# Deeper lookahead in the expert pipeline: more row-tile transposes in flight, a longer ring of activated hidden tiles, and second matmuls issued further behind the first

A Trainium2 kernel in raw Bass, reviewed for correctness before it was run.

## The reference

~~~python
import numpy as np
import jax
import jax.numpy as jnp
def _softmax(x, axis=-1):
    return jax.nn.softmax(x, axis=axis)
def _gelu(x):
    return jax.nn.gelu(x, approximate=True)
def _silu(x):
    return jax.nn.silu(x)
def _sigmoid(x):
    return jax.nn.sigmoid(x)
def _layernorm(x, axis=-1, eps=1e-05):
    m = jnp.mean(x, axis=axis, keepdims=True)
    v = jnp.var(x, axis=axis, keepdims=True)
    return (x - m) / jnp.sqrt(v + eps)
def _scatter_add(tgt, idx, src, axis=0):
    return tgt.at[idx].add(src)
def _segment_sum(src, seg, n):
    return jax.ops.segment_sum(src, seg, n)
kernel_name = 'mk_macaron_d1_jaxref_r8_f735e7'
def setup_inputs(seed: int=0):
    np.random.seed(seed)
    _w = jnp.asarray
    def _L0_attn_setup():
        import jax, jax.numpy as jnp
        import numpy as np
        D_MODEL = 128
        N_HEADS = 16
        D_HEAD = D_MODEL // N_HEADS
        EPS = 1e-06
        B, N = (1, 256)
        def _phi(x):
            return jax.nn.elu(x) + 1.0
        def _split_heads(y, b, n):
            return y.reshape(b, n, N_HEADS, D_HEAD).transpose(0, 2, 1, 3)
        key = jax.random.key(seed)
        ks = jax.random.split(key, 10)
        s = 1.0 / np.sqrt(D_MODEL)
        return {'x': jax.random.normal(ks[0], (B, N, D_MODEL), dtype=jnp.float32), 'mask': jnp.tril(jnp.ones((N, N), dtype=bool)), 'Wq': jax.random.normal(ks[1], (D_MODEL, D_MODEL), dtype=jnp.float32) * s, 'bq': jax.random.normal(ks[2], (D_MODEL,), dtype=jnp.float32) * s, 'Wk': jax.random.normal(ks[3], (D_MODEL, D_MODEL), dtype=jnp.float32) * s, 'bk': jax.random.normal(ks[4], (D_MODEL,), dtype=jnp.float32) * s, 'Wv': jax.random.normal(ks[5], (D_MODEL, D_MODEL), dtype=jnp.float32) * s, 'bv': jax.random.normal(ks[6], (D_MODEL,), dtype=jnp.float32) * s, 'Wo': jax.random.normal(ks[7], (D_MODEL, D_MODEL), dtype=jnp.float32) * s, 'bo': jax.random.normal(ks[8], (D_MODEL,), dtype=jnp.float32) * s}
    _L0_attn_in = _L0_attn_setup()
    def _L0_ffn_setup():
        import jax, jax.numpy as jnp
        import numpy as np
        NUM_EXPERTS = 8
        TOP_K = 2
        B, S, D, DF = (4, 256, 128, 512)
        key = jax.random.key(seed)
        ks = jax.random.split(key, 5)
        scale_in = 1.0 / np.sqrt(D)
        scale_ff = 1.0 / np.sqrt(DF)
        return {'x': jax.random.normal(ks[0], (B, S, D), dtype=jnp.float32), 'Wg': jax.random.normal(ks[1], (D, NUM_EXPERTS), dtype=jnp.float32) * scale_in, 'W1': jax.random.normal(ks[2], (NUM_EXPERTS, D, DF), dtype=jnp.float32) * scale_in, 'b1': jnp.zeros((NUM_EXPERTS, DF), dtype=jnp.float32), 'W2': jax.random.normal(ks[3], (NUM_EXPERTS, DF, D), dtype=jnp.float32) * scale_ff, 'b2': jnp.zeros((NUM_EXPERTS, D), dtype=jnp.float32)}
    _L0_ffn_in = _L0_ffn_setup()
    _d = {'L0_attn_x': _L0_attn_in['x'], 'L0_attn_mask': _L0_attn_in['mask'], 'L0_attn_Wq': _L0_attn_in['Wq'], 'L0_attn_bq': _L0_attn_in['bq'], 'L0_attn_Wk': _L0_attn_in['Wk'], 'L0_attn_bk': _L0_attn_in['bk'], 'L0_attn_Wv': _L0_attn_in['Wv'], 'L0_attn_bv': _L0_attn_in['bv'], 'L0_attn_Wo': _L0_attn_in['Wo'], 'L0_attn_bo': _L0_attn_in['bo'], 'L0_ffn_Wg': _L0_ffn_in['Wg'], 'L0_ffn_W1': _L0_ffn_in['W1'], 'L0_ffn_b1': _L0_ffn_in['b1'], 'L0_ffn_W2': _L0_ffn_in['W2'], 'L0_ffn_b2': _L0_ffn_in['b2']}
    _x0 = _d['L0_attn_x']
    _d['L0_attn_x'] = jax.random.normal(jax.random.fold_in(jax.random.key(seed), 1), (1, 2048, 128), dtype=_x0.dtype)
    del _x0
    return _d
def reference(L0_attn_x, L0_attn_mask, L0_attn_Wq, L0_attn_bq, L0_attn_Wk, L0_attn_bk, L0_attn_Wv, L0_attn_bv, L0_attn_Wo, L0_attn_bo, L0_ffn_Wg, L0_ffn_W1, L0_ffn_b1, L0_ffn_W2, L0_ffn_b2):
    def _L0_attn_ref(x, mask, Wq, bq, Wk, bk, Wv, bv, Wo, bo):
        import jax, jax.numpy as jnp
        import numpy as np
        D_MODEL = 128
        N_HEADS = 16
        D_HEAD = D_MODEL // N_HEADS
        EPS = 1e-06
        B, N = (1, 256)
        def _phi(x):
            return jax.nn.elu(x) + 1.0
        def _split_heads(y, b, n):
            return y.reshape(b, n, N_HEADS, D_HEAD).transpose(0, 2, 1, 3)
        b, n, _ = x.shape
        q = _phi(_split_heads(x @ Wq.T + bq, b, n))
        k = _phi(_split_heads(x @ Wk.T + bk, b, n))
        v = _split_heads(x @ Wv.T + bv, b, n)
        kv = jnp.einsum('bhnd,bhne->bhnde', k, v)
        kv_prefix = jnp.cumsum(kv, axis=2)
        k_prefix = jnp.cumsum(k, axis=2)
        numer = jnp.einsum('bhnd,bhnde->bhne', q, kv_prefix)
        denom = jnp.einsum('bhnd,bhnd->bhn', q, k_prefix)[..., None]
        out_heads = numer / (denom + EPS)
        merged = out_heads.transpose(0, 2, 1, 3).reshape(b, n, D_MODEL)
        return merged @ Wo.T + bo
    def _L0_ffn_ref(x, Wg, W1, b1, W2, b2):
        import jax, jax.numpy as jnp
        import numpy as np
        NUM_EXPERTS = 8
        TOP_K = 2
        B, S, D, DF = (4, 256, 128, 512)
        gate_logits = jnp.einsum('bsd,de->bse', x, Wg)
        top_w, top_i = jax.lax.top_k(gate_logits, TOP_K)
        top_w = jax.nn.softmax(top_w.astype(jnp.float32), axis=-1).astype(x.dtype)
        onehot = jax.nn.one_hot(top_i, NUM_EXPERTS, dtype=x.dtype)
        w_per_expert = jnp.einsum('bske,bsk->bse', onehot, top_w)
        results = jnp.zeros_like(x)
        for i in range(NUM_EXPERTS):
            h = jax.nn.gelu(jnp.einsum('bsd,df->bsf', x, W1[i]) + b1[i])
            out_i = jnp.einsum('bsf,fd->bsd', h, W2[i]) + b2[i]
            results = results + w_per_expert[..., i:i + 1] * out_i
        return results
    x = L0_attn_x
    x = x + 0.5 * _L0_ffn_ref(_layernorm(x, axis=-1), L0_ffn_Wg, L0_ffn_W1, L0_ffn_b1, L0_ffn_W2, L0_ffn_b2)
    x = x + _L0_attn_ref(_layernorm(x, axis=-1), L0_attn_mask, L0_attn_Wq, L0_attn_bq, L0_attn_Wk, L0_attn_bk, L0_attn_Wv, L0_attn_bv, L0_attn_Wo, L0_attn_bo)
    x = x + 0.5 * _L0_ffn_ref(_layernorm(x, axis=-1), L0_ffn_Wg, L0_ffn_W1, L0_ffn_b1, L0_ffn_W2, L0_ffn_b2)
    return x
_drawn_inputs = setup_inputs
def setup_inputs(seed=0):
    import zlib
    import numpy as np
    out = dict(_drawn_inputs(seed))
    spreads = {'L0_ffn_b1': (0.0, 0.1), 'L0_ffn_b2': (0.0, 0.1)}
    factors = {'L0_attn_bq': 22.089, 'L0_attn_bk': 26.072, 'L0_attn_Wq': 3.116}
    for name, (base, spread) in spreads.items():
        noise = np.random.default_rng([zlib.crc32(name.encode()), seed]).standard_normal(out[name].shape)
        drawn = base * np.exp(spread * noise) if base else spread * noise
        out[name] = jnp.asarray(drawn.astype(out[name].dtype))
    for name, factor in factors.items():
        out[name] = (out[name] * factor).astype(out[name].dtype)
    return out
~~~

## The kernel before

This version passed the check below.

Parts that the change does not touch are left out, as marked.

~~~python
from contextlib import ExitStack
import concourse.bass as bass
from concourse import mybir
F32 = mybir.dt.float32
F32R = mybir.dt.float32r
BF16 = mybir.dt.bfloat16
I32 = mybir.dt.int32
U32 = mybir.dt.uint32
ALU = mybir.AluOpType
ACT = mybir.ActivationFunctionType
AX = mybir.AxisListType
P = 128
RING = 3
def at_least(eng, sem, value):
    if isinstance(value, int) and value <= 0:
        return
    eng.wait_ge(sem, value)
def macaron_kernel(nc, x_d, xT_d, Wa, ba, Wg, W1b, W2, b2, out_d):
    D, T = xT_d.shape
    E, DF = W2.shape[0], W2.shape[1]
    H, DH = 16, D // 16
    NT = T // P
    FC = DF // P
    TOPK = 2
    NL = TOPK * T // P
    NS = NL + E - 1
    QD = 3 * D
    VE = DH + 1
    LN_EPS, ATT_EPS = 1e-5, 1e-6
    CH = 4
    WARM_GATE = (4, 5)
    ACT_NORMS = 10
    WARM_COUNTS, WARM_HOTS, WARM_INVERSE, WARM_EXPERTS, WARM_PREFIX = 8, 4, 4, 8, 8
    NC = NT // CH
    KT = TOPK * NT
    HOTS = ((0, 8), (8, 15), (15, 22))
    ACT_HOTS = ((22, 27), (27, 32))
    GATHERS = 6
    WEIGHTS = 6
    PLACES = 2
    ITEM_STEPS = 21
    assert D == P and NS % RING == 0 and GATHERS % RING == 0 and WEIGHTS % RING == 0 and T & (T - 1) == 0
    with ExitStack() as ctx:
        def sb(name, shape, dt=F32):
            return ctx.enter_context(nc.sbuf_tensor(name, shape, dt))
        def sem(name):
            return ctx.enter_context(nc.semaphore(name))
        banks = ctx.enter_context(nc.psum_tensor("banks", [P, 8, 512], F32))
        ident = sb("ident", [P, P])
        blank = sb("blank", [P, 4 * P], BF16)
        tri = sb("tri", [P, P])
        strict_bf = sb("strict_bf", [P, P], BF16)
        ones_bf = sb("ones_bf", [P, P], BF16)
        per_feature = sb("per_feature", [1, P])
        center = sb("center", [P, P])
        before = sb("before", [P, E, E])
        upto = sb("upto", [P, E, E])
        head_mask = sb("head_mask", [P, VE, H])
        slot_no = sb("slot_no", [P, NS])
        lane_no = sb("lane_no", [P, P], BF16)
        tile_no = sb("tile_no", [P, NT, NL], BF16)
        own_lane = sb("own_lane", [P, TOPK])
        w2 = sb("w2", [P, E * DF])
        w1b = sb("w1b", [P, WEIGHTS, DF + FC])
        b2_blk = sb("b2_blk", [P, CH * P])
        wg = sb("wg", [P, E])
# ... lines 67 to 73 left out
        xnT = rows_sb[:, NT * P:]
        xgT = rows_sb
        neg_mean = sb("neg_mean", [P, NT])
        spread = sb("spread", [P, NT])
# ... lines 78 to 131 left out
        pos_i = sb("pos_i", [P, TOPK * NT], I32)
        hi_i = sb("hi_i", [P, TOPK * NT], I32)
        lo_i = sb("lo_i", [P, TOPK * NT], I32)
        lo_f = sb("lo_f", [P, TOPK * NT])
        off = sb("off", [P, TOPK * NT - ACT_HOTS[0][0], P], BF16)
        warm = sb("warm", [P, 2, 3])
        lo_hot = sb("lo_hot", [P, TOPK * NT, P], BF16)
        hi_hot = sb("hi_hot", [P, TOPK * NT, NL], BF16)
        hi_val = sb("hi_val", [P, TOPK * NT, 2, NL], BF16)
        tile_of = sb("tile_of", [P, NL])
        pair_row = sb("pair_row", [P, NL], I32)
        src_row = sb("src_row", [P, NL], I32)
        top = sb("top", [P, TOPK, NT])
        gap = sb("gap", [P, NT])
        gap_exp = sb("gap_exp", [P, NT])
        gap_den = sb("gap_den", [P, NT])
        half_w = sb("half_w", [P, TOPK, NT])
        h_pre = sb("h_pre", [P, RING, DF])
        h_act = sb("h_act", [P, RING, DF])
        y_back = sb("y_back", [P, TOPK, NT, P])
        xg = y_back[:, :, :, :].rearrange("p k t d -> p (k t) d")
        y_sum = y_back[:, :, :, :].rearrange("p k t d -> p (k t d)")
        diag = sb("diag", [P, NT, P])
        xa = sb("xa", [P, 2, P])
        xaT = sb("xaT", [P, 2, P])
        neg = sb("neg", [P, 2, 2 * P])
        expo = sb("expo", [P, 2, 2 * P])
        qk = sb("qk", [P, 2, 2 * P])
        vx = sb("vx", [P, 2, VE, H])
        qT = sb("qT", [P, 2, P])
        kv = sb("kv", [P, 2, DH, P])
        state = sb("state", [P, H * VE])
        state_raw = sb("state_raw", [P, H * VE])
        prod = sb("prod", [P, VE * P])
        local = sb("local", [P, VE, H])
        nd = sb("nd", [P, VE, H])
        den = sb("den", [P, H])
# ... lines 169 to 171 left out
        xn_rows = [nc.dram_tensor(f"xn_rows{f}", [T, D], F32).ap() for f in range(2)]
        y_rows = [nc.dram_tensor(f"y_rows{f}", [TOPK * T, D], F32).ap() for f in range(2)]
        x_in = [sem(f"x_in{c}") for c in range(NC)]
        wg_in, w2_in, b2_in, attn_in = map(sem, ("wg_in", "w2_in", "b2_in", "attn_in"))
        w1b_in = [sem(f"w1b_in{r}") for r in range(WEIGHTS)]
        experts_ready, expert_w_ready = sem("experts_ready"), sem("expert_w_ready")
        w_all_ready, w_allT_ps, w_allT_sb = map(
# ... lines 179 to 194 left out
        hi_ready = sem("hi_ready")
        inter_ps = sem("inter_ps")
        hot_ready, back_ps, table_ready = sem("hot_ready"), sem("back_ps"), sem("table_ready")
        lo_ready, off_ready, act_hot_ready = sem("lo_ready"), sem("off_ready"), sem("act_hot_ready")
        gap_ready, gap_exp_ready = sem("gap_ready"), sem("gap_exp_ready")
        gathered = [sem(f"gathered{r}") for r in range(GATHERS)]
        scattered = sem("scattered")
        xg_ps, xg_sb, h_ps, h_biased, h_gelu = map(sem, ("xg_ps", "xg_sb", "h_ps", "h_biased", "h_gelu"))
        y_ps, y_sb = map(sem, ("y_ps", "y_sb"))
        y_loaded = [[sem(f"y_loaded{k}_{c}") for c in range(NC)] for k in range(TOPK)]
        xa_sb, xa_ps, xaT_sb, qkv_ps = map(sem, ("xa_sb", "xa_ps", "xaT_sb", "qkv_ps"))
        neg_sb, exp_sb, v_sb, phi_sb = map(sem, ("neg_sb", "exp_sb", "v_sb", "phi_sb"))
        qT_ps, qT_sb, kv_sb, prefix_ps = map(sem, ("qT_ps", "qT_sb", "kv_sb", "prefix_ps"))
        state_ps, state_sb, raw_sb = map(sem, ("state_ps", "state_sb", "raw_sb"))
        prod_sb, local_sb, nd_sb, den_sb, rden_sb = map(sem, ("prod_sb", "local_sb", "nd_sb", "den_sb", "rden_sb"))
        merged_sb, m_ps, mT_sb, proj_ps, x_attn = map(sem, ("merged_sb", "m_ps", "mT_sb", "proj_ps", "x_attn"))
        x_final, out_stored = sem("x_final"), sem("out_stored")
        item_step, tiles_ready, zeroed = sem("item_step"), sem("tiles_ready"), sem("zeroed")
        xg_bank = banks[:, 0, 0:P]
        def y_bank(r): return banks[:, 5 + r, 0:P]
        def h_bank(r): return banks[:, 2 + r, :]
        w_allT_bank = banks[:, 1, 0:P]
        def mix_bank(c): return banks[:, (1, 2, 0, 3)[c], :]
        PARTS = (((0, NT // 2), (NT // 2, NT)), ((0, NT - 2), (NT - 2, NT)))
        def logit_bank(f, k):
            bank, first = (((6, 0), (0, 0)), ((3, H * VE), (0, 0)))[f][k]
            return banks[:, bank, first:first + NT * (E + 1 - f)]
        def parts_done(f, k):
            return len(PARTS[0]) * f + k + 1
        before_bank = banks[:, 7, 0:NT * E]
        count_bank = banks[:, 1, 0:E]
        back_bank = banks[:, 0, 0:2 * NL]
        prefix_bank = banks[:, 0:3, 0:VE // 3 * P]
        qkv_bank = banks[:, 4, 0:QD]
        xa_bank, qT_bank, xn_bank = banks[:, 5, 0:P], banks[:, 5, P:2 * P], banks[:, 4, QD:QD + P]
        def xn_tail_bank(t): return banks[:, (1, 2, 4, 5)[t % 4], 0:P]
        inter_bank = banks[:, 3, 0:H * VE]
        proj_bank, m_bank = banks[:, 6, 0:P], banks[:, 6, P:2 * P]
        state_bank = banks[:, 7, 0:H * VE]
        def uses(r, ring, n):
            return (n - 1 - r) // ring + 1
        block = ctx.enter_context(nc.Block())
        @block.sync
        def _(sp):
# ... lines 239 to 244 left out
            sp.dma_start(bias[:, :], ba).then_inc(attn_in, 16)
            sp.dma_start(w2[:, :].rearrange("p (e n) -> p e n", n=P),
                         W2.rearrange("e (c p) d -> p (e c) d", p=P)).then_inc(w2_in, 16)
            sp.dma_start(b2_blk[:, :], b2).then_inc(b2_in, 16)
            for f in range(2):
                rows = xn_rows[f].rearrange("(p s) d -> p s d", p=P)
                for c in range(NC):
                    if f == 0:
                        sp.wait_ge(xn_ready, min(CH * (c + 1), ACT_NORMS))
                        at_least(sp, xn_pool, CH * (c + 1) - ACT_NORMS)
                    else:
                        sp.wait_ge(xn_ready, ACT_NORMS + CH * (c + 1))
                    sp.dma_start(rows[:, c * CH:(c + 1) * CH, :],
                                 xn[:, c * CH:(c + 1) * CH, :]).then_inc(xn_stored, 16)
                sp.wait_ge(experts_ready, f + 1)
                base = NS * f
                def stage(i, r):
                    e = sp.value_load(expert_i[P - 1:P, bass.ds(i, 1)], min_val=0, max_val=E - 1)
                    at_least(sp, h_ps, base + i - WEIGHTS + 1)
                    at_least(sp, h_biased, base + i - WEIGHTS + 1)
                    sp.dma_start(w1b[:, r, :], W1b[bass.ds(e, 1), :, :].rearrange("a p n -> (a p) n")).then_inc(w1b_in[r], 16)
                for r in range(WEIGHTS):
                    stage(r, r)
                with sp.Fori(1, NS // WEIGHTS) as j:
                    for r in range(WEIGHTS):
                        stage(j * WEIGHTS + r, r)
                for i in range(NS // WEIGHTS * WEIGHTS, NS):
                    stage(i, i % WEIGHTS)
                sp.wait_ge(scattered, 16 * NL * (f + 1))
                back_rows = y_rows[f].rearrange("(k p t) d -> k p t d", k=TOPK, p=P)
                for c in range(NC):
# ... lines 276 to 284 left out
        def _(pool):
# ... lines 286 to 290 left out
            g.affine_select(out=center[:, :], in_=center[:, :], compare_op=ALU.not_equal, fill=1.0 - 1.0 / D, base=0,
                            pattern=[[-1, P]], channel_multiplier=1).then_inc(center_ready, 1)
            g.memset(ident[:, :], 0.0).then_inc(const_step, 1)
            g.memset(tri[:, :], 1.0).then_inc(const_step, 1)
            g.memset(strict_bf[:, :], 1.0).then_inc(const_step, 1)
# ... lines 296 to 306 left out
            flt = dict(allow_small_or_imprecise_dtypes=True)
            g.iota(slot_no[:, :], pattern=[[1, NS]], base=0, channel_multiplier=0, **flt).then_inc(consts, 1)
            g.iota(lane_no[:, :], pattern=[[1, P]], base=0, channel_multiplier=0, **flt).then_inc(consts, 1)
            g.iota(tile_no[:, :, :], pattern=[[1, NT], [0, NL]], base=0, channel_multiplier=0, **flt).then_inc(consts, 1)
            g.iota(own_lane[:, :], pattern=[[P, TOPK]], base=0, channel_multiplier=1, **flt).then_inc(consts, 1)
            g.affine_select(out=tri[:, :], in_=tri[:, :], compare_op=ALU.is_ge, fill=0.0, base=0,
                            pattern=[[1, P]], channel_multiplier=-1).then_inc(consts, 1)
# ... lines 314 to 319 left out
            g.affine_select(out=head_mask[:, :, :], in_=head_mask[:, :, :], compare_op=ALU.is_ge, fill=0.0,
                            base=DH - 1, pattern=[[0, VE], [DH, H]], channel_multiplier=-1).then_inc(consts, 1)
            g.memset(minus_half[:, :], -0.5).then_inc(const_step, 1)
            g.memset(halves_scale[:, :, 0], -0.5).then_inc(const_step, 1)
# ... lines 324 to 333 left out
            def ffn_moves(f):
# ... lines 335 to 337 left out
                for n in range(NL + lag):
                    if n < NL:
                        at_least(pool, xg_ps, NL * f + n - GATHERS + 1)
                        g.indirect_dma_start(
                            out=xg[:, n, :], out_offset=None, in_=xn_rows[f][:, :],
                            in_offset=bass.IndirectOffsetOnAxis(ap=src_row[:, n:n + 1], axis=0),
                        ).then_inc(gathered[n % GATHERS], 16)
                    i = n - lag
                    if i >= 0:
# ... lines 347 to 352 left out
            def reciprocal_root(k):
                a, b = k * CH, (k + 1) * CH
                pool.wait_ge(att_var, min(k, 1) + 1)
                g.tensor_tensor(rstd[:, a:b], var[:, a:b], minus_half[:, a:b], ALU.pow).then_inc(att_rstd, 1)
            ffn_moves(0)
# ... lines 358 to 397 left out
            for i in range(NT):
# ... lines 399 to 403 left out
                if i % 2 == 0:
                    add_bo(i // 2)
                if i > CH and i % CH == 3:
                    ln3_moments(i // CH - 1)
                if i > 2 * CH and i % CH == 1:
                    ln3_roots(i // CH - 2)
                if 0 < i:
# ... lines 411 to 416 left out
        def _(act):
            s = nc.scalar
            def ffn(f):
                if f == 0:
                    act.wait_ge(center_ready, 1)
                    s.activation(warm[:, f, 2:3], eps[:, 0:1], ACT.Sqrt)
                    act.wait_ge(fold_ps, 1)
                    s.copy(wg_mid[:, 0:E], banks[:, 1, 0:E]).then_inc(mid_sb, 1)
                    for t in range(NT):
                        if t % CH == 0:
# ... lines 427 to 438 left out
                first = ACT_HOTS[0][0]
                for k, (a, b) in enumerate(ACT_HOTS):
                    for q in range(a, b):
                        ins = s.activation(off[:, q - first, :], lane_no[:, :], ACT.Square, scale=-1.0, bias=lo_f[:, q:q + 1])
                    ins.then_inc(off_ready, 1)
                    act.wait_ge(off_ready, len(ACT_HOTS) * f + k + 1)
                    s.activation(lo_hot[:, a:b, :], off[:, a - first:b - first, :], ACT.Relu, scale=-1.0,
                                 bias=tri[:, P - 1:P]).then_inc(act_hot_ready, 1)
                if f == 0:
                    act.wait_ge(fold_ps, 2)
                    s.copy(w_fold[:, :], banks[:, 4, :]).then_inc(fold_sb, 1)
                s.activation(warm[:, f, 0:1], tri[:, 0:1], ACT.Exp)
                act.wait_ge(gap_ready, f + 1)
                s.activation(gap_exp[:, :], gap[:, :], ACT.Exp).then_inc(gap_exp_ready, 1)
                s.activation(warm[:, f, 1:2], tri[:, 0:1], ACT.Gelu_apprx_tanh)
                base = NS * f
                def rows(n):
                    act.wait_ge(xg_ps, NL * f + n + 1)
                    s.copy(xgT[:, n * P:(n + 1) * P], xg_bank).then_inc(xg_sb, 1)
                    s.activation(y_sum[:, n * P:(n + 1) * P], ident[:, :], ACT.Copy, scale=0.0).then_inc(zeroed, 1)
                def step(i, r, lead=True):
                    if lead:
                        rows(i + 2)
                    act.wait_ge(h_biased, base + i + 1)
                    at_least(act, y_ps, base + i - RING + 1)
                    s.activation(h_act[:, r, :], h_pre[:, r, :], ACT.Gelu_apprx_tanh).then_inc(h_gelu, 1)
                def weights(t):
                    s.activation(diag[:, t, :], ident[:, :], ACT.Copy, scale=half_w[:, 0, t:t + 1]).then_inc(diag_ready, 1)
                rows(0)
                rows(1)
                step(0, 0)
                act.wait_ge(w_allT_ps, f + 1)
                s.copy(w_allT[:, :], w_allT_bank).then_inc(w_allT_sb, 1)
                step(1, 1)
                step(2, 2)
                act.wait_ge(half_ready, f + 1)
                for t in range(NT):
                    step(RING + t, t % RING)
                    weights(t)
                for i in range(RING + NT, NS):
                    step(i, i % RING, lead=(i + 2 < NL))
                if f == 0:
                    s.activation(warm[:, f, 2:3], tri[:, 0:1], ACT.Exp)
            ffn(0)
            def norm_3(t):
                act.wait_ge(ln3_ready, t // CH + 1)
                s.activation(xn[:, t, :], x[:, t, :], ACT.Identity,
                             bias=shift_3[:, t:t + 1], scale=rstd_3[:, t:t + 1]).then_inc(xn_ready, 1)
            def turned_3(t, bank):
                act.wait_ge(xnT_ps, t + 1)
                s.copy(xnT[:, (t % 2) * P:(t % 2 + 1) * P], bank).then_inc(xnT_sb, 1)
            def norm(i):
                if i % CH == 0:
                    act.wait_ge(shift_ready, i // CH + 1)
                at_least(act, xa_ps, i - 1)
                s.activation(xa[:, i % 2, :], x[:, i, :], ACT.Identity,
                             bias=shift[:, i:i + 1], scale=rstd[:, i:i + 1]).then_inc(xa_sb, 1)
            def pre(i):
                r = i % 2
                act.wait_ge(xa_ps, i + 1)
                at_least(act, qkv_ps, i - 1)
                s.copy(xaT[:, r, :], xa_bank).then_inc(xaT_sb, 1)
                act.wait_ge(qkv_ps, i + 1)
                at_least(act, exp_sb, i - 1)
                s.activation(neg[:, r, :], qkv_bank[:, 0:2 * P], ACT.Relu, scale=-1.0).then_inc(neg_sb, 1)
                at_least(act, kv_sb, i - 1)
                at_least(act, state_ps, i - 1)
                s.copy(vx[:, r, 0:DH, :], qkv_bank[:, 2 * P:QD].rearrange("p (h d) -> p d h", h=H)).then_inc(v_sb, 1)
                if i >= 4:
                    turned_3(i - 4, xn_bank)
# ... lines 509 to 511 left out
            def post(i):
                act.wait_ge(m_ps, i + 1)
                at_least(act, proj_ps, i - 1)
                s.copy(mT[:, i % 2, :], m_bank).then_inc(mT_sb, 1)
            act.wait_ge(consts, 14)
            norm(0)
# ... lines 518 to 521 left out
            NORM_LAG = 2 * CH + 3
            for i in range(NT):
                act.wait_ge(qT_ps, i + 1)
                at_least(act, inter_ps, i - 1)
                s.copy(qT[:, i % 2, :], qT_bank).then_inc(qT_sb, 1)
                if i:
                    post(i - 1)
# ... lines 529 to 532 left out
                if i + 1 < NT:
                    act.wait_ge(state_ps, i + 1)
                    at_least(act, state_sb, i)
                    s.copy(state_raw[:, :], state_bank).then_inc(raw_sb, 1)
                if i + 3 < NT:
                    norm(i + 3)
# ... lines 539 to 547 left out
        def _(dve):
# ... lines 549 to 574 left out
            def gate_and_route(f):
# ... lines 576 to 668 left out
                dve.wait_ge(item_step, done[0])
                v.tensor_scalar(expert_i[:, :], expert_no[:, :], float(E - 1), None, ALU.min).then_inc(experts_ready, 1)
                v.tensor_scalar(place[:, :, 1], expert_no[:, :], float(E - 1), float(DF), ALU.min,
                                ALU.mult).then_inc(expert_w_ready, 1)
# ... lines 673 to 686 left out
                dve.wait_ge(item_step, done[0])
                v.tensor_scalar(place[:, :, 0], item_tile[:, :], float(NL - 1), float(P), ALU.min,
                                ALU.mult).then_inc(tiles_ready, 1)
                both = logit[:, :, :].unsqueeze(1).to_broadcast([P, TOPK, NT, E])
# ... lines 691 to 712 left out
                dve.wait_ge(item_step, done[0])
                assert done[0] == ITEM_STEPS * (f + 1)
            def experts(f):
                base = NS * f
                def hidden(i, r, q):
                    dve.wait_ge(h_ps, base + i + 1)
                    at_least(dve, h_gelu, base + i - RING + 1)
                    v.tensor_tensor(h_pre[:, r, :].rearrange("p (c n) -> p c n", c=FC),
                                    h_bank(r).rearrange("p (c n) -> p c n", c=FC),
                                    w1b[:, q, DF:DF + FC].unsqueeze(2).to_broadcast([P, FC, P]),
                                    ALU.add).then_inc(h_biased, 1)
                def output(i, r):
                    col = dve.value_load(place[P - 1:P, bass.ds(i, 1), 0], min_val=0, max_val=(NL - 1) * P)
                    dve.wait_ge(y_ps, base + i + 1)
                    dve.wait_ge(zeroed, NL * f + (min(i, NL - 1) if isinstance(i, int) else i) + 1)
                    at_least(dve, y_sb, base + i)
                    total = y_sum[:, bass.ds(col, P)]
                    v.scalar_tensor_tensor(out=total, in0=y_bank(r), scalar=own_item[:, bass.ds(i, 1)], in1=total,
                                           op0=ALU.mult, op1=ALU.add).then_inc(y_sb, 1)
                dve.wait_ge(tiles_ready, f + 1)
                def step(i, q):
                    if not isinstance(i, int) or i < NS:
                        hidden(i, q % RING, q)
                    if not isinstance(i, int) or i >= 2:
                        output(i - 2, (q - 2) % RING)
                loops = (NL - 1) // WEIGHTS
                for i in range(WEIGHTS):
                    step(i, i)
                with dve.Fori(1, loops) as j:
                    for q in range(WEIGHTS):
                        step(j * WEIGHTS + q, q)
                for i in range(loops * WEIGHTS, NS + 2):
                    step(i, i % WEIGHTS)
            def phi(i):
                dve.wait_ge(exp_sb, i + 1)
                at_least(dve, local_sb, i - 1)
                at_least(dve, kv_sb, i - 1)
                at_least(dve, state_ps, i - 1)
                v.scalar_tensor_tensor(out=qk[:, i % 2, :], in0=qkv_bank[:, 0:2 * P], scalar=0.0, in1=expo[:, i % 2, :],
                                       op0=ALU.max, op1=ALU.add).then_inc(phi_sb, 1)
            def combine(f):
                def moments_2(c):
                    dve.wait_ge(x_mid, (c + 1) * CH)
                    for t in range(c * CH, (c + 1) * CH):
                        v.bn_stats(stats[:, t, :], x[:, t, :]).then_inc(stats_ready, 1)
                for c in range(NC):
                    dve.wait_ge(mix_ps, NC * f + c + 1)
                    dve.wait_ge(y_loaded[1][c], 16 * (f + 1))
                    for t in range(c * CH, (c + 1) * CH):
                        v.scalar_tensor_tensor(out=x[:, t, :], in0=y_back[:, 1, t, :], scalar=half_w[:, 1, t:t + 1],
                                               in1=mix_bank(c)[:, (t % CH) * P:(t % CH + 1) * P],
                                               op0=ALU.mult, op1=ALU.add).then_inc(x_final if f else x_mid, 1)
                    if f == 0 and c == 1:
                        attention_shift(0)
                    if f == 0:
                        moments_2(c)
                    if f == 0 and c == 0:
                        dve.wait_ge(stats_ready, CH)
                        variance(0, CH, att_var)
                    if f == 0 and c == NC - 2:
                        phi(0)
                if f == 0:
# ... lines 775 to 824 left out
        def _(pe):
# ... lines 826 to 831 left out
            def gate():
                def logits(k):
                    a, b = PARTS[0][k]
                    for t in range(a, b):
                        if t % CH == 0:
                            pe.wait_ge(xT_in[t // CH], 16)
                        last = mm(logit_bank(0, k)[:, t * (E + 1):(t + 1) * (E + 1)], xnT[:, t * P:(t + 1) * P],
                                  wg_mid[:, :], start=True, stop=True)
                    last.then_inc(logits_ps, 1)
                pe.wait_ge(center_ready, 1)
                pe.wait_ge(wg_in, 16)
                mm(banks[:, 1, 0:E], center[:, :], wg[:, :], start=True, stop=True).then_inc(fold_ps, 1)
                keep_warm(WARM_GATE[1])
                pe.wait_ge(mid_sb, 2)
# ... lines 846 to 848 left out
            def fold():
                pe.wait_ge(attn_in, 16 * 2)
                mm(banks[:, 4, 0:QD], per_feature[:, :], bias[:, 0:QD], start=True, stop=False)
                mm(banks[:, 4, 0:QD], center[:, :], w_attn[:, 0:QD], start=False, stop=True)
                mm(banks[:, 4, QD:], tri[0:1, :], bias[:, QD:], start=True, stop=True).then_inc(fold_ps, 1)
            def route(f):
                for k, (a, b) in enumerate(PARTS[f]):
                    pe.wait_ge(chosen_ready, parts_done(f, k))
                    for t in range(a, b):
                        last = mm(count_bank, ones_bf[:, :], chosen[:, t, :], start=(t == 0), stop=(t == NT - 1))
                    if b == NT:
                        last.then_inc(counts_ps, 1)
                    for t in range(a, min(b, NT - 1)):
                        left = NT - 1 - t
                        mm(before_bank[:, (t + 1) * E:], ones_bf[:, :],
                           chosen[:, t, :].unsqueeze(1).to_broadcast([P, left, E]), start=(t == 0),
                           stop=False, skip_group_check=True)
                mm(before_bank, strict_bf[:, :], chosen[:, :, :].rearrange("p t e -> p (t e)"),
                   start=False, stop=True, skip_group_check=True).then_inc(before_ps, 1)
                if f == 0:
                    fold()
# ... lines 870 to 874 left out
                for a, b in groups:
# ... lines 876 to 879 left out
                    for q in range(a, b):
                        last = mm(back_bank, lo_hot[:, q, :], hi_val[:, q, :, :].rearrange("p a s -> p (a s)"),
                                  start=(q == groups[0][0]), stop=(q == groups[-1][1] - 1))
                last.then_inc(back_ps, 1)
                keep_warm(WARM_INVERSE)
            def experts(f):
                base = NS * f
                pe.wait_ge(table_ready, f + 1)
                keep_warm(WARM_EXPERTS)
# ... lines 889 to 892 left out
                def places(i):
                    n = min(PLACES, NS - i)
                    _, v = nc.values_load_multi_w_load_instructions(
                        place[P - 1:P, i:i + n, :].rearrange("p i a -> p (i a)"), engines=[mybir.EngineType.PE],
                        min_val=0, max_val=(NL - 1) * P,
                        skip_runtime_bounds_check_because="the table is clamped where it is written")
                    for k in range(n):
                        at[i + k] = v[2 * k], nc.s_assert_within(v[2 * k + 1], 0, (E - 1) * DF, skip_runtime_bounds_check_because="the table is clamped where it is written")
                at = {}
                def hidden(i):
                    r, q = i % RING, i % WEIGHTS
                    pe.wait_ge(w1b_in[q], 16 * (i // WEIGHTS + 1 + uses(q, WEIGHTS, NS) * f))
                    pe.wait_ge(xg_sb, NL * f + min(i, NL - 1) + 1)
                    at_least(pe, h_biased, base + i - RING + 1)
                    for c in range(FC):
                        last = mm(h_bank(r)[:, c * P:(c + 1) * P], w1b[:, q, c * P:(c + 1) * P], xgT[:, bass.ds(at[i][0], P)],
                                  start=True, stop=True)
                    last.then_inc(h_ps, 1)
                def output(i, r):
                    col = at[i][1]
                    pe.wait_ge(h_gelu, base + i + 1)
                    at_least(pe, y_sb, base + i - RING + 1)
                    for c in range(FC):
                        last = mm(y_bank(r), h_act[:, r, c * P:(c + 1) * P], w2[:, bass.ds(col + c * P, P)],
                                  start=(c == 0), stop=(c == FC - 1))
                    last.then_inc(y_ps, 1)
                def transposed_rows(n):
                    r = n % GATHERS
                    pe.wait_ge(gathered[r], 16 * (n // GATHERS + 1 + uses(r, GATHERS, NL) * f))
                    at_least(pe, xg_sb, NL * f + n)
                    pe.transpose(xg_bank, xg[:, n, :], ident[:, :]).then_inc(xg_ps, 1)
                def step(i):
                    if i + 2 < NL:
                        transposed_rows(i + 2)
                    if i + 1 < NS:
                        hidden(i + 1)
                    if i + 2 < NS and (i + 2) % PLACES == 0:
                        places(i + 2)
                    if i:
                        output(i - 1, (i - 1) % RING)
                places(0)
                transposed_rows(0)
                hidden(0)
                transposed_rows(1)
                def mix_start(c):
                    rows = slice(c * CH * E, (c + 1) * CH * E)
                    mm(mix_bank(c), w_allT[rows, :], b2_blk[rows, :], start=True, stop=False, skip_group_check=True)
                    for t in range(c * CH, (c + 1) * CH):
                        mm(mix_bank(c)[:, (t % CH) * P:(t % CH + 1) * P], ident[:, :], x[:, t, :],
                           start=False, stop=False, skip_group_check=True)
                step(0)
                pe.wait_ge(w_all_ready, f + 1)
                pe.transpose(w_allT_bank, w_all[:, :, :].rearrange("p t e -> p (t e)"), ident[:, :]).then_inc(w_allT_ps, 1)
                step(1)
                if f == 0:
                    pe.wait_ge(b2_in, 16)
                pe.wait_ge(w_allT_sb, f + 1)
                mix_start(0)
                for i in range(2, NS):
                    step(i)
                output(NS - 1, (NS - 1) % RING)
                for c in range(1, NC):
                    mix_start(c)
                pe.wait_ge(diag_ready, NT * (f + 1))
            def mix(f, c):
                pe.wait_ge(y_loaded[0][c], 16 * (f + 1))
                for t in range(c * CH, (c + 1) * CH):
                    last = mm(mix_bank(c)[:, (t % CH) * P:(t % CH + 1) * P], diag[:, t, :], y_back[:, 0, t, :],
                              start=False, stop=True, skip_group_check=True)
                last.then_inc(mix_ps, 1)
            gate()
            route(0)
            experts(0)
            wqkv = w_fold[:, 0:QD]
            def turn_3(t, bank):
                pe.wait_ge(x_attn, t + 1)
                at_least(pe, xnT_sb, t)
                pe.transpose(bank, x[:, t, :], ident[:, :]).then_inc(xnT_ps, 1)
            def gate_3(t, part=0, done=False):
                pe.wait_ge(xnT_sb, t + 1)
                last = mm(logit_bank(1, part)[:, t * E:(t + 1) * E], xnT[:, (t % 2) * P:(t % 2 + 1) * P], wg_mid[:, 0:E],
                          start=True, stop=True)
                if done:
                    last.then_inc(logits_ps, 1)
            def turn_x(i):
                pe.wait_ge(xa_sb, i + 1)
                at_least(pe, xaT_sb, i)
                at_least(pe, qT_sb, i - 1)
                pe.transpose(xa_bank, xa[:, i % 2, :], ident[:, :]).then_inc(xa_ps, 1)
            def project(i):
                at_least(pe, phi_sb, i)
# ... lines 984 to 986 left out
                pe.wait_ge(xaT_sb, i + 1)
                mm(qkv_bank, xaT[:, i % 2, :], wqkv, start=True, stop=True).then_inc(qkv_ps, 1)
            def turn_m(i):
                pe.wait_ge(merged_sb, i + 1)
                at_least(pe, x_attn, i)
                pe.transpose(m_bank, merged[:, i % 2, :], ident[:, :]).then_inc(m_ps, 1)
            def out_proj(i):
                pe.wait_ge(mT_sb, i + 1)
                mm(proj_bank, mT[:, i % 2, :], w_attn[:, QD:], start=True, stop=True).then_inc(proj_ps, 1)
            def attn(i):
                r = i % 2
                lead = i + 2 < NT
                pe.wait_ge(phi_sb, i + 1)
                pe.wait_ge(xaT_sb, min(i + 2, NT))
                pe.transpose(qT_bank, qk[:, r, 0:P], ident[:, :]).then_inc(qT_ps, 1)
                if i == 0:
                    keep_warm(WARM_PREFIX)
# ... lines 1004 to 1010 left out
                mm(prefix_bank[:, 2, 0:2 * P], tri[:, :], kv[:, r, 2 * n:, :].rearrange("p e n -> p (e n)"),
                   start=True, stop=True)
                mm(prefix_bank[:, 2, 2 * P:], tri[:, :], qk[:, r, P:2 * P], start=True, stop=True).then_inc(prefix_ps, 1)
                if i:
                    turn_m(i - 1)
# ... lines 1016 to 1021 left out
                if i >= 3:
                    gate_3(i - 3)
                mm(inter_bank, qT[:, r, :], state[:, :], start=True, stop=True).then_inc(inter_ps, 1)
                if i:
                    out_proj(i - 1)
                if lead:
                    project(i + 2)
                if i + 1 < NT:
                    mm(state_bank, qk[:, r, P:2 * P], vx[:, r, :, :].rearrange("p e h -> p (e h)"),
                       start=(i == 0), stop=True, skip_group_check=True).then_inc(state_ps, 1)
                if not lead:
                    pe.wait_ge(phi_sb, NT)
# ... lines 1034 to 1056 left out
_INS = ['x_tiles', 'x_T', 'W_attn', 'b_attn', 'L0_ffn_Wg', 'W1b', 'L0_ffn_W2', 'b2_blk']
def kernel(**inputs):
# ... lines 1059 to 1064 left out
    E, D, DF = W1.shape
    inputs['W1b'] = _np.concatenate([W1, b1.reshape(E, DF // P, P).transpose(0, 2, 1)], axis=2)
    x, b2 = _np.asarray(inputs['L0_attn_x']), _np.asarray(inputs['L0_ffn_b2'])
    NT, CH = x.shape[1] // P, P // (4 * E)
# ... lines 1069 to 1077 left out
    for name in _INS:
        a = _np.ascontiguousarray(inputs[name])
        arrays[f"in_{name}"] = a
        args.append(nc.dram_tensor(f"in_{name}", a.shape, _mybir.dt.from_np(a.dtype), kind="ExternalInput").ap())
    shape = inputs['L0_attn_x'].shape
    out = nc.dram_tensor("out_0", shape, _mybir.dt.float32, kind="ExternalOutput").ap()
# ... lines 1084 to 1087 left out
~~~

## The change

The change loosens the lockstep between the tensor, scalar and vector engines in the expert loop. Gathered row tiles are transposed up to four ahead into four 128-column slots of PSUM, following a schedule `turned(i)` that both the tensor and scalar engines walk. The second matmul of an item is issued four items after its first, with `h_act` enlarged from three to six slots so that GELU results can wait. The vector engine's accumulation moves back by the same distance, so no engine should stall on the latest result of another.

~~~diff
--- before.py
+++ after.py
@@ -37,10 +37,13 @@
     ACT_HOTS = ((22, 27), (27, 32))
     GATHERS = 6
     WEIGHTS = 6
     PLACES = 2
+    TURNS = 4
+    BEHIND = 3
+    ACTS = 6
     ITEM_STEPS = 21
-    assert D == P and NS % RING == 0 and GATHERS % RING == 0 and WEIGHTS % RING == 0 and T & (T - 1) == 0
+    assert D == P and NS % RING == 0 and GATHERS % RING == 0 and WEIGHTS % RING == 0 and WEIGHTS % ACTS == 0 and T & (T - 1) == 0
     with ExitStack() as ctx:
         def sb(name, shape, dt=F32):
             return ctx.enter_context(nc.sbuf_tensor(name, shape, dt))
         def sem(name):
@@ -146,9 +149,9 @@
         gap_exp = sb("gap_exp", [P, NT])
         gap_den = sb("gap_den", [P, NT])
         half_w = sb("half_w", [P, TOPK, NT])
         h_pre = sb("h_pre", [P, RING, DF])
-        h_act = sb("h_act", [P, RING, DF])
+        h_act = sb("h_act", [P, ACTS, DF])
         y_back = sb("y_back", [P, TOPK, NT, P])
         xg = y_back[:, :, :, :].rearrange("p k t d -> p (k t) d")
         y_sum = y_back[:, :, :, :].rearrange("p k t d -> p (k t d)")
         diag = sb("diag", [P, NT, P])
@@ -209,9 +212,11 @@
         prod_sb, local_sb, nd_sb, den_sb, rden_sb = map(sem, ("prod_sb", "local_sb", "nd_sb", "den_sb", "rden_sb"))
         merged_sb, m_ps, mT_sb, proj_ps, x_attn = map(sem, ("merged_sb", "m_ps", "mT_sb", "proj_ps", "x_attn"))
         x_final, out_stored = sem("x_final"), sem("out_stored")
         item_step, tiles_ready, zeroed = sem("item_step"), sem("tiles_ready"), sem("zeroed")
-        xg_bank = banks[:, 0, 0:P]
+        def xg_bank(n): return banks[:, 0, (n % TURNS) * P:(n % TURNS + 1) * P]
+        def turned(i):
+            return min(i + 3 + min(max(i, 0) // 3, TURNS - 2), NL)
         def y_bank(r): return banks[:, 5 + r, 0:P]
         def h_bank(r): return banks[:, 2 + r, :]
         w_allT_bank = banks[:, 1, 0:P]
         def mix_bank(c): return banks[:, (1, 2, 0, 3)[c], :]
@@ -453,31 +458,31 @@
                 s.activation(warm[:, f, 1:2], tri[:, 0:1], ACT.Gelu_apprx_tanh)
                 base = NS * f
                 def rows(n):
                     act.wait_ge(xg_ps, NL * f + n + 1)
-                    s.copy(xgT[:, n * P:(n + 1) * P], xg_bank).then_inc(xg_sb, 1)
+                    s.copy(xgT[:, n * P:(n + 1) * P], xg_bank(n)).then_inc(xg_sb, 1)
                     s.activation(y_sum[:, n * P:(n + 1) * P], ident[:, :], ACT.Copy, scale=0.0).then_inc(zeroed, 1)
-                def step(i, r, lead=True):
-                    if lead:
-                        rows(i + 2)
+                def step(i):
+                    for n in range(turned(i - 1), turned(i)):
+                        rows(n)
                     act.wait_ge(h_biased, base + i + 1)
-                    at_least(act, y_ps, base + i - RING + 1)
-                    s.activation(h_act[:, r, :], h_pre[:, r, :], ACT.Gelu_apprx_tanh).then_inc(h_gelu, 1)
+                    at_least(act, y_ps, base + i - ACTS + 1)
+                    s.activation(h_act[:, i % ACTS, :], h_pre[:, i % RING, :], ACT.Gelu_apprx_tanh).then_inc(h_gelu, 1)
                 def weights(t):
                     s.activation(diag[:, t, :], ident[:, :], ACT.Copy, scale=half_w[:, 0, t:t + 1]).then_inc(diag_ready, 1)
                 rows(0)
                 rows(1)
-                step(0, 0)
+                step(0)
                 act.wait_ge(w_allT_ps, f + 1)
                 s.copy(w_allT[:, :], w_allT_bank).then_inc(w_allT_sb, 1)
-                step(1, 1)
-                step(2, 2)
+                step(1)
+                step(2)
                 act.wait_ge(half_ready, f + 1)
                 for t in range(NT):
-                    step(RING + t, t % RING)
+                    step(RING + t)
                     weights(t)
                 for i in range(RING + NT, NS):
-                    step(i, i % RING, lead=(i + 2 < NL))
+                    step(i)
                 if f == 0:
                     s.activation(warm[:, f, 2:3], tri[:, 0:1], ACT.Exp)
             ffn(0)
             def norm_3(t):
@@ -732,17 +737,17 @@
                 dve.wait_ge(tiles_ready, f + 1)
                 def step(i, q):
                     if not isinstance(i, int) or i < NS:
                         hidden(i, q % RING, q)
-                    if not isinstance(i, int) or i >= 2:
-                        output(i - 2, (q - 2) % RING)
+                    if not isinstance(i, int) or i > BEHIND:
+                        output(i - BEHIND - 1, (q - BEHIND - 1) % RING)
                 loops = (NL - 1) // WEIGHTS
                 for i in range(WEIGHTS):
                     step(i, i)
                 with dve.Fori(1, loops) as j:
                     for q in range(WEIGHTS):
                         step(j * WEIGHTS + q, q)
-                for i in range(loops * WEIGHTS, NS + 2):
+                for i in range(loops * WEIGHTS, NS + BEHIND + 1):
                     step(i, i % WEIGHTS)
             def phi(i):
                 dve.wait_ge(exp_sb, i + 1)
                 at_least(dve, local_sb, i - 1)
@@ -907,30 +912,30 @@
                     for c in range(FC):
                         last = mm(h_bank(r)[:, c * P:(c + 1) * P], w1b[:, q, c * P:(c + 1) * P], xgT[:, bass.ds(at[i][0], P)],
                                   start=True, stop=True)
                     last.then_inc(h_ps, 1)
-                def output(i, r):
-                    col = at[i][1]
+                def output(i):
+                    col, r, a = at[i][1], i % RING, i % ACTS
                     pe.wait_ge(h_gelu, base + i + 1)
                     at_least(pe, y_sb, base + i - RING + 1)
                     for c in range(FC):
-                        last = mm(y_bank(r), h_act[:, r, c * P:(c + 1) * P], w2[:, bass.ds(col + c * P, P)],
+                        last = mm(y_bank(r), h_act[:, a, c * P:(c + 1) * P], w2[:, bass.ds(col + c * P, P)],
                                   start=(c == 0), stop=(c == FC - 1))
                     last.then_inc(y_ps, 1)
                 def transposed_rows(n):
                     r = n % GATHERS
                     pe.wait_ge(gathered[r], 16 * (n // GATHERS + 1 + uses(r, GATHERS, NL) * f))
-                    at_least(pe, xg_sb, NL * f + n)
-                    pe.transpose(xg_bank, xg[:, n, :], ident[:, :]).then_inc(xg_ps, 1)
+                    at_least(pe, xg_sb, NL * f + n - TURNS + 1)
+                    pe.transpose(xg_bank(n), xg[:, n, :], ident[:, :]).then_inc(xg_ps, 1)
                 def step(i):
-                    if i + 2 < NL:
-                        transposed_rows(i + 2)
+                    for n in range(turned(i - 1), turned(i)):
+                        transposed_rows(n)
                     if i + 1 < NS:
                         hidden(i + 1)
                     if i + 2 < NS and (i + 2) % PLACES == 0:
                         places(i + 2)
-                    if i:
-                        output(i - 1, (i - 1) % RING)
+                    if i >= BEHIND:
+                        output(i - BEHIND)
                 places(0)
                 transposed_rows(0)
                 hidden(0)
                 transposed_rows(1)
@@ -949,9 +954,10 @@
                 pe.wait_ge(w_allT_sb, f + 1)
                 mix_start(0)
                 for i in range(2, NS):
                     step(i)
-                output(NS - 1, (NS - 1) % RING)
+                for i in range(NS - BEHIND, NS):
+                    output(i)
                 for c in range(1, NC):
                     mix_start(c)
                 pe.wait_ge(diag_ready, NT * (f + 1))
             def mix(f, c):
~~~

## The check

The check is the build for the chip, then a run in the instruction-level simulator with its race detector on. The run must end, and the outputs must be finite and agree with the reference within bounds. The ways it can end:

A. it passes
B. a data race: two accesses to the same memory (SBUF, PSUM or DRAM) that nothing orders, a PSUM bank conflict among them
C. a semaphore race: a wait that different increments can meet, or an increment or clear that is not ordered with a wait and can change what the wait sees
D. deadlock or hang: instructions wait on each other for ever, whether the build finds the cycle, the simulator stops, or the run times out
E. NaN or inf turns up in an output or on the way
F. wrong values: finite, but they differ from the reference by more than the check allows
G. a read of memory that was never written or still holds another tile's data, or an access out of bounds
H. the build refuses the kernel: no space, an operand or instruction that the hardware rules do not allow, or a check of the builder such as low-precision accumulation
I. the chip stops the program with an error

## The review, before the run

The sizes are NT = 16, NL = 32, NS = 39, RING = 3 and ACTS = 6.

**Schedule.** `turned(-1)` is 2, `turned(0..2)` is 3, 4, 5, and `turned(3)` is 7. `turned(6)` is 11, then `turned(i)` is i+5 up to 32. With rows 0 and 1 issued by hand, each row 0..31 appears once, in the same order on the tensor and scalar engines.

**h_act.** GELU i writes slot i%6 after `at_least(act, y_ps, base + i - ACTS + 1)`, so output i-6 has finished reading. Safe.

**h_pre, h banks, y banks.** Three slots each, and the old waits still hold. `h_gelu` ≥ i-2 guards `h_pre`, `h_biased` ≥ i-2 guards the h bank, and `y_sb` ≥ i-2 guards the y bank. Each slot has its own bank.

**Counts.** The tensor engine issues outputs 0..35 in `step` and 36..38 in the tail. The vector engine issues output i-4 for i = 4..42, which is 0..38. Its dynamic loop covers i = 6..29, so the lowest dynamic output is 2. The `(q - BEHIND - 1) % RING` slot matches because WEIGHTS is a multiple of 3.

**Zeroing.** `y_sum` shares memory with `xg`. The scalar engine zeroes tile n after `xg_ps`, and accumulation still waits on `zeroed`. Safe.

**Deadlock between engines.** Vector output i-4 needs tensor output i-4, issued in tensor step i-1 behind hidden(i). That hidden needs `h_biased` only through i-3. Scalar step i needs rows through i+4, which the tensor engine transposes at the head of its own step i, waiting for copies through row i. No cycle.

The Pool gather/scatter loop is less certain because `lag` is not shown. Assume scatter i waits for output i+7. Gather n+1 follows scatter n-lag, which needs output n-lag+7, hence tensor step n-lag+10 and row n-lag+14. So `lag` must be at least 14, where at least 10 was enough before.

**Space and registers.** `h_act` grows by 6 KiB per partition, and the visible buffers leave room. `at[i][1]` lives two items longer, a modest rise in register use.

**xg_bank, the least trusted place.** The four slots are `banks[:, 0, (n % TURNS) * P:(n % TURNS + 1) * P]`. All four are columns of PSUM bank 0, on all 128 partitions.

Before, transpose n waited for `xg_sb` ≥ n, so copy n-1 had left the bank before the next write. Now it waits for `at_least(pe, xg_sb, NL * f + n - TURNS + 1)`. That guards reuse of the same 128 columns and leaves copies n-3, n-2 and n-1 unordered against the write.

Take tensor step 3 with f = 0. It issues transposes 5 and 6 back to back. Transpose 5 raises `xg_ps` to 6, which releases the scalar engine's `s.copy(xgT[...], xg_bank(5))`, a read of columns 128:256. Transpose 6 asks only for `xg_sb` ≥ 3 and writes columns 256:384. No semaphore separates that read from that write. The same holds for rows 9 and 10, and whenever the tensor engine runs ahead.

The Trainium skill's page "PSUM — Partial Sum Buffer" says that two engines in one bank and 32-partition quadrant at once collide even at disjoint columns, and that guarding must go by bank.

The rest of the kernel keeps that rule. `turn_x` waits on `qT_sb` only because `xa_bank` and `qT_bank` share bank 5. `turn_m` waits on `x_attn` because `m_bank` and `proj_bank` share bank 6. The two parts of `logit_bank(0, k)` sit in different banks though their columns would not overlap. No line closes this for bank 0.

**Numerics.** Same operations on the same operands, with accumulation still in item order. Values should be unchanged if the accesses were clean.

Chances: A 15%, B 73%, C 1%, D 7%, E 0.5%, F 1%, G 0.5%, H 1.5%, I 0.5%.

Forecast: B

## The result

The version failed with a data race.

~~~text
PsumBankConflict: PSUM bank conflict (core 0): Activation READ(banks) and the earlier PE WRITE(banks) both use PSUM bank 0, partitions 0-31, and nothing orders them: the earlier instruction is PE instruction #124 and engine Activation is only synchronized with PE instructions through #123. Two engines may not access one 2048-byte PSUM bank within the same 32-partition quadrant at the same time, reads included and whether or not their bytes overlap (here partitions 0-127 on PE and 0-127 on Activation): the bank is one single-ported RAM per partition and the hardware does not arbitrate. On trn2 the NEFF runs to completion and NRT reports TRAINIUM_NC_ERROR_TYPE_PSUM_COLLISION (NRT_EXEC_COMPLETED_WITH_ERR, code 1004), a colliding read can return corrupted data and a colliding Activation or DVE write is mostly dropped; measured for every pairing of a PE write, an Activation read or write and a DVE read or write in one block, clean across quadrants and across banks. Order the two with a semaphore wait, or put them on different banks. (neuron-cc's scheduler fences such pairs, in a pass concourse does not run; Tile serializes the accesses to each PSUM bank.)
Prior Instruction I-4431 :  PE Matmult wait:S[gathered2]>=16 out=[dt.float32@banks_set+256:[[4096, 128], [1, 128]]] in=[dt.float32@ident_set:[[128, 128], [1, 128]], dt.float32@y_back_set+256:[[4096, 128], [1, 128]]] start_tensor_calc=True stop_tensor_calc=True is_transpose=True tile_size=(128, 128) tile_position=(0, 0)  update:S[xg_ps]++1
Current Instruction I-1515 : ACT TensorCopy wait:S[xg_ps]>=2 out=[dt.float32@rows_sb_set+128:[[4096, 128], [1, 128]]] in=[dt.float32@banks_set+128:[[4096, 128], [1, 128]]]  update:S[xg_sb]++1
~~~

## The repair

A later version passed the same check. Against the failing version:

~~~diff
--- before.py
+++ after.py
@@ -32,20 +32,21 @@
     ACT_NORMS = 10
     WARM_COUNTS, WARM_HOTS, WARM_INVERSE, WARM_EXPERTS, WARM_PREFIX = 8, 4, 4, 8, 8
     NC = NT // CH
     KT = TOPK * NT
     HOTS = ((0, 8), (8, 15), (15, 22))
     ACT_HOTS = ((22, 27), (27, 32))
     GATHERS = 6
     WEIGHTS = 6
     PLACES = 2
-    TURNS = 4
+    TURNS = 2
     BEHIND = 3
+    AHEAD = 4
     ACTS = 6
     ITEM_STEPS = 21
     assert D == P and NS % RING == 0 and GATHERS % RING == 0 and WEIGHTS % RING == 0 and WEIGHTS % ACTS == 0 and T & (T - 1) == 0
     with ExitStack() as ctx:
         def sb(name, shape, dt=F32):
             return ctx.enter_context(nc.sbuf_tensor(name, shape, dt))
         def sem(name):
             return ctx.enter_context(nc.semaphore(name))
         banks = ctx.enter_context(nc.psum_tensor("banks", [P, 8, 512], F32))
@@ -207,24 +208,24 @@
         y_loaded = [[sem(f"y_loaded{k}_{c}") for c in range(NC)] for k in range(TOPK)]
         xa_sb, xa_ps, xaT_sb, qkv_ps = map(sem, ("xa_sb", "xa_ps", "xaT_sb", "qkv_ps"))
         neg_sb, exp_sb, v_sb, phi_sb = map(sem, ("neg_sb", "exp_sb", "v_sb", "phi_sb"))
         qT_ps, qT_sb, kv_sb, prefix_ps = map(sem, ("qT_ps", "qT_sb", "kv_sb", "prefix_ps"))
         state_ps, state_sb, raw_sb = map(sem, ("state_ps", "state_sb", "raw_sb"))
         prod_sb, local_sb, nd_sb, den_sb, rden_sb = map(sem, ("prod_sb", "local_sb", "nd_sb", "den_sb", "rden_sb"))
         merged_sb, m_ps, mT_sb, proj_ps, x_attn = map(sem, ("merged_sb", "m_ps", "mT_sb", "proj_ps", "x_attn"))
         x_final, out_stored = sem("x_final"), sem("out_stored")
         item_step, tiles_ready, zeroed = sem("item_step"), sem("tiles_ready"), sem("zeroed")
-        def xg_bank(n): return banks[:, 0, (n % TURNS) * P:(n % TURNS + 1) * P]
+        def xg_bank(n): return banks[:, n % TURNS, 0:P]
         def turned(i):
-            return min(i + 3 + min(max(i, 0) // 3, TURNS - 2), NL)
+            return min(i + 3 + min(max(i, 0) // 3, AHEAD - 2), NL)
         def y_bank(r): return banks[:, 5 + r, 0:P]
         def h_bank(r): return banks[:, 2 + r, :]
-        w_allT_bank = banks[:, 1, 0:P]
+        w_allT_bank = banks[:, 7, 0:P]
         def mix_bank(c): return banks[:, (1, 2, 0, 3)[c], :]
         PARTS = (((0, NT // 2), (NT // 2, NT)), ((0, NT - 2), (NT - 2, NT)))
         def logit_bank(f, k):
             bank, first = (((6, 0), (0, 0)), ((3, H * VE), (0, 0)))[f][k]
             return banks[:, bank, first:first + NT * (E + 1 - f)]
         def parts_done(f, k):
             return len(PARTS[0]) * f + k + 1
         before_bank = banks[:, 7, 0:NT * E]
         count_bank = banks[:, 1, 0:E]
@@ -943,27 +944,27 @@
                     rows = slice(c * CH * E, (c + 1) * CH * E)
                     mm(mix_bank(c), w_allT[rows, :], b2_blk[rows, :], start=True, stop=False, skip_group_check=True)
                     for t in range(c * CH, (c + 1) * CH):
                         mm(mix_bank(c)[:, (t % CH) * P:(t % CH + 1) * P], ident[:, :], x[:, t, :],
                            start=False, stop=False, skip_group_check=True)
                 step(0)
                 pe.wait_ge(w_all_ready, f + 1)
                 pe.transpose(w_allT_bank, w_all[:, :, :].rearrange("p t e -> p (t e)"), ident[:, :]).then_inc(w_allT_ps, 1)
                 step(1)
-                if f == 0:
-                    pe.wait_ge(b2_in, 16)
+                step(2)
                 pe.wait_ge(w_allT_sb, f + 1)
-                mix_start(0)
-                for i in range(2, NS):
+                for i in range(3, NS):
                     step(i)
                 for i in range(NS - BEHIND, NS):
                     output(i)
-                for c in range(1, NC):
+                if f == 0:
+                    pe.wait_ge(b2_in, 16)
+                for c in range(NC):
                     mix_start(c)
                 pe.wait_ge(diag_ready, NT * (f + 1))
             def mix(f, c):
                 pe.wait_ge(y_loaded[0][c], 16 * (f + 1))
                 for t in range(c * CH, (c + 1) * CH):
                     last = mm(mix_bank(c)[:, (t % CH) * P:(t % CH + 1) * P], diag[:, t, :], y_back[:, 0, t, :],
                               start=False, stop=True, skip_group_check=True)
                 last.then_inc(mix_ps, 1)
             gate()
~~~

## Which parts matter

Each of these was run through the same check:

- only the part of the repair at lines 41 to 43 (from `TURNS = 4`) of the failing version: failed with a data race, as before
- only the part of the repair at lines 952 to 956 (from `if f == 0:`) of the failing version: failed with a data race, as before
- only the part of the repair at lines 960 to 960 (from `for c in range(1, NC):`) of the failing version: failed with a data race, as before
- the repair without its part at lines 216 to 221 (from `def xg_bank(n): return banks[:, 0, (n % TURNS) * P:(n % TURNS + 1) * P`) of the failing version: failed with a data race, as before
- the repair without its part at lines 952 to 956 (from `if f == 0:`) of the failing version: failed with a data race ("PsumBankConflict: PSUM bank conflict (core 0): PE WRITE(banks) and the earlier Activation READ(banks) both use PSUM bank 1, partitions 0-31, and nothing orders them: the earlier instruction is Activation instruction #54 and engine PE is only synchronized with Activation instructions through #53. Two engines may not access one 2048-byte PSUM bank within the same 32-partition quadrant at the same time, reads included and whether or not their bytes overlap (here partitions 0-127 on Activation and 0-127 on PE): the bank is one single-ported RAM per partition")
- the repair without its part at lines 960 to 960 (from `for c in range(1, NC):`) of the failing version: gave wrong values ("output 0 (1, 2048, 128): relative error 5.604e-01 (under 2e-2 is asked for); farthest at (0, 54, 96): 1.325663447380066 for -5.008722305297852")

## Why

The fault lies in two lines that act together. `def xg_bank(n): return banks[:, 0, (n % TURNS) * P:(n % TURNS + 1) * P]` puts all four row slots in PSUM bank 0. `at_least(pe, xg_sb, NL * f + n - TURNS + 1)` then orders a transpose only against the last reader of its own 128 columns. Before the change the wait was `NL * f + n`, so copy n-1 had left the bank before transpose n wrote it.

The first clash comes at start-up. The tensor engine issues `transposed_rows(1)` and then enters `step(0)`, whose range runs from `turned(-1)` = 2 to `turned(0)` = 3, so transpose 2 follows directly. With f = 0 its wait value is 2 - 4 + 1 = -1, and `at_least` returns without waiting.

The printed prior instruction agrees. It waits only on `gathered2`, reads `y_back_set+256` (row 2) and writes `banks_set+256`. The scalar copy of row 1 waits for `S[xg_ps]>=2` and reads `banks_set+128`. That wait covers transpose 1, which is PE #123. Transpose 2 is #124, so the read and the write share bank 0 with nothing between them.

The repair cures this and does not merely quiet the checker. `banks[:, n % TURNS, 0:P]` with `TURNS = 2` alternates rows between banks 0 and 1. Transpose n now waits for `xg_sb` ≥ n-1, so copy n-2, the last reader of that bank, is done. The copy that may still be running, n-1, is in the other bank.

The constants alone (lines 41 to 43) still raced. They leave two slots in bank 0 and a wait that does not cover copy n-1. The repair without lines 216 to 221 raced too, so that part, which holds the bank choice, is needed. Lines 41 to 43 are needed with it by the code: they define `AHEAD`, and `n % 4` would run into banks 2 and 3, which are `h_bank` slots (not run).

The other parts follow from taking bank 1, which had held `w_allT_bank` and `mix_bank(0)`.
- **Lines 952 to 956.** Without them `mix_start(0)` still writes bank 1 after `step(1)`, and the run raced there. The message fits the code: `w_allT_sb` orders the tensor engine through the copy of `w_allT`, and the next scalar instruction is the copy of row 3, a read of bank 1.
- **Line 960.** Without it `mix_start(0)` is never issued, since the other part has removed the early call, and the `b2_in` wait is gone as well. `mix(f, 0)` then works on a bank that lacks the bias and residual terms. That run gave wrong values.
- **`w_allT_bank` to bank 7.** Transpose 3 waits for `xg_sb`, not for `w_allT_sb`, so bank 1 would clash with the copy of `w_allT`. This line was not run on its own.

`ACTS`, `BEHIND` and the larger `h_act` have nothing to do with the fault. The repair leaves them alone and passes. It also keeps the four-row lookahead through `AHEAD = 4`.

The evidence does not show further clashes in the failing version, because only the first is printed. It does not separate the move of `step(2)` ahead of the `w_allT_sb` wait from the rest of its part.

## On a chip

It would do harm on a chip whenever the two accesses overlap in time: the scalar copy could take corrupted data into `xgT`, and the run would end with status 1004. This rests on the Trainium skill's page "PSUM — Partial Sum Buffer", which reports collisions on one bank and quadrant even at disjoint columns, and on the tool message. How often the overlap would occur in this kernel was not run.

## The review in hindsight

The review was right. The deciding step was to compare the wait with the bank instead of with the slot: "That guards reuse of the same 128 columns and leaves copies n-3, n-2 and n-1 unordered against the write." It then checked the rest of the kernel, where `turn_x` and `turn_m` wait because two areas share a bank, and found no such line for bank 0.

Two details can be added. The worked example, rows 5 and 6, is unordered by the code as the review says, but the clash that was printed comes earlier, between rows 1 and 2, where the wait value is -1 and `at_least` does nothing. The claim of three unordered copies holds in the steady state but not at the start: `hidden(0)` waits for `xg_sb` ≥ 1, so at transpose 2 only copy 1 is loose.

The deadlock concern about `lag` rested on lines left out. The repaired version keeps the same lookahead schedule and distance and passes, so it did not hang.

## What to carry to other kernels

When one PSUM buffer is split into several slots so that a producer can run ahead, count slots in banks, not in columns. A wait that protects only the slot being reused does not by itself order the neighbouring slots' readers in the same bank. Work out the wait value at the first trips, where a relaxed count can fall to zero or below and vanish. When a slot moves to another bank, follow every other user of that bank, and where an accumulation's start is moved, check that it is still issued exactly once.
